# A change to a kernel

A Trainium2 kernel in raw Bass. Each change is traced through the code before it is run; then its result is given, and at the end why.

## The inputs

The reference program's inputs, by name, type and shape:

~~~text
L0_attn_inputs: float32 [8, 2048, 512]
L0_attn_W_rkv: float32 [512, 1536]
L0_attn_b_rkv: float32 [1536]
L0_attn_W_o: float32 [512, 512]
L0_attn_b_o: float32 [512]
L0_attn_nu_log: float32 [512]
L0_attn_gamma_log: float32 [512]
L0_ffn_W_r: float32 [512, 512]
L0_ffn_W_k: float32 [512, 512]
L0_ffn_W_v: float32 [512, 512]
L0_ffn_mu_r: float32 [512]
L0_ffn_mu_k: float32 [512]
~~~

## The kernel

This version passes the check below. Parts that the changes do not touch are left out, as marked.

~~~python
import math
from contextlib import ExitStack
import concourse.bass as bass
from concourse import mybir
F32 = mybir.dt.float32
F32R = mybir.dt.float32r
ALU = mybir.AluOpType
ACT = mybir.ActivationFunctionType
P = 128
H = 512
NC = H // P
TB = 512
NT = TB // P
HALF = TB // 2
HT = NT // 2
NH = 2
EPS_LN = 1e-5
EPS_DEN = 1e-6
class Step:
    def __init__(self, per_batch, s=None, batch=None, j=0, blocks=0):
        self.per_batch, self.batch, self.blocks = per_batch, batch, blocks
        self.s = s if batch is None else j
    def back(self, n):
        return Step(self.per_batch, self.s - n if self.batch is None else None, self.batch, self.s - n, self.blocks)
    def exists(self):
        return self.batch is not None or 0 <= self.s < self.blocks
    def first_of_batch(self):
        return self.s % self.per_batch == 0
    def first(self):
        return self.batch is None and self.s == 0
    def second(self):
        return self.batch is None and self.s == 1
    def last(self):
        return self.batch is None and self.s == self.blocks - 1
    def in_finale(self):
        return self.batch is None and self.s >= self.blocks - 2
    def block(self):
        return self.s if self.batch is None else self.batch * self.per_batch + self.s
    def count(self, per_step, n):
        if self.batch is None:
            v = per_step * self.s + n
            return v if v > 0 else None
        return self.batch * (per_step * self.per_batch) + (per_step * self.s + n)
def wait(eng, sem, value):
    if value is not None:
        eng.wait_ge(sem, value)
OTHERS = [("WO", 0, 4), ("T", 0, 4), ("K", 0, 4), ("R", 0, 2), ("V", 0, 2), ("R", 2, 2), ("V", 2, 2)]
SLOTS = [(name, first + i) for name, first, n in OTHERS for i in range(n)]
NBANK = 4
EXACT = (0, 3)
WARM = 7
KEY, VALUE, GATE = range(3)
ORDER = (KEY, GATE, VALUE)
FINALE = [(name, back, first + i, bank + i) for name, back, first, n, bank in [
    ("WO", 1, 0, 4, 0), ("T", 1, 0, 4, 0), ("K", 1, 0, 4, 0), ("WO", 0, 0, 4, 4), ("R", 1, 0, 2, 0), ("V", 1, 0, 2, 2),
    ("T", 0, 0, 4, 4), ("R", 1, 2, 2, 0), ("V", 1, 2, 2, 2), ("K", 0, 0, 4, 4), ("R", 0, 0, 4, 0), ("V", 0, 0, 4, 4)]
    for i in range(n)]
def slot_of(name, index):
    return SLOTS.index((name, index))
def finale_of(s, name, index):
    back = s.blocks - 1 - s.s
    return [n for n, use in enumerate(FINALE) if use[:3] == (name, back, index)][0]
def program(nc, xT, x, w_rkv, w_o, w_r, w_k, w_v, b_rkv, b_o, nu_log, gamma_log, mu_r, mu_k, out, seq):
# ... lines 64 to 70 left out
    with ExitStack() as ctx:
        def sb(name, shape, dt=F32):
            return ctx.enter_context(nc.sbuf_tensor(name, shape, dt))
        def sem(name):
            return ctx.enter_context(nc.semaphore(name))
        def split(name, shape):
            hi = sb(name + "_hi", shape, F32R)
            value = sb(name + "_f", shape, F32)
            size = 4 * math.prod(shape[1:])
            lo = nc.alloc_sbuf_tensor_at(name + "_lo", shape, F32R, offset=nc.sbuf_base - size)
            return hi, lo, value
        wrkv_at = math.ceil(nc.sbuf_base / P) * P
        wrkv_hi, wrkv_lo, wrkv_f = split("wrkv", [P, NC, 3, NC, P])
        wo_hi, wo_lo, wo_f = split("wo", [P, NC, H])
# ... lines 85 to 89 left out
        att_hi, att_lo, att_f = split("att", [P, NC, TB])
# ... lines 91 to 103 left out
        gate = sb("gate", [P, 2, TB])
        key = sb("key", [P, 2, TB])
        kv = sb("kv", [P, TB])
        u2 = sb("u2", [P, TB])
# ... lines 108 to 110 left out
        carry = sb("carry", [P, 2, NC])
# ... lines 112 to 117 left out
        gamma = sb("gamma", [P, NC])
# ... lines 119 to 128 left out
        bankA = [ctx.enter_context(nc.psum_tensor(f"bankA{i}", [P, TB], F32)) for i in range(NBANK)]
        bankB = [ctx.enter_context(nc.psum_tensor(f"bankB{i}", [P, 512], F32)) for i in range(NBANK)]
        def psum_of(s, name, index):
            if s.in_finale():
                bank = FINALE[finale_of(s, name, index)][3]
                return bankB[bank] if bank < NBANK else bankA[bank - NBANK]
            return bankB[slot_of(name, index) % NBANK]
        def inputs(s):
            return (xk_hi, x_first_low, xk_f) if s.first() else (x_hi, x_lo, x_f)
        def mixed_gate(s, half):
            return (xr_last_hi, xr_last_lo, xr_last_f) if s.last() and half else (xr_hi, xr_lo, xr_f)
        def mixed(s):
            return (x_hi, x_lo, x_f) if s.last() else (xk_hi, xk_lo, xk_f)
        def gate_rows(s, tile):
            return att_f[:, tile] if s.last() else t[:, tile % HT]
        def z_rows(s, tile):
            return z_last[:, :, tile * P:(tile + 1) * P] if s.last() else z[:, tile]
        def result_rows(s, tile):
            return att_f[:, tile] if s.last() else z[:, tile]
        def like_z(s, rows):
            return rows.rearrange("p (c n) -> p c n", c=NC) if s.last() else rows
# ... lines 150 to 154 left out
        w_lo_made = [sem(f"w_lo_made{i}") for i in range(4)]
# ... lines 156 to 165 left out
        ready = {n: sem(n + "_ready") for n in ("WO", "T", "R", "K", "V")}
        x_first = [sem(f"x_first{c}") for c in range(NC)]
        x_loaded = [sem(f"x_loaded{c}") for c in range(NC)]
        y_loaded = [sem(f"y_loaded{i}") for i in range(HT)]
        stored = [sem(f"stored{i}") for i in range(NT)]
        x_hi_made, x_lo_made, x_first_lo = sem("x_hi_made"), sem("x_lo_made"), sem("x_first_lo")
        att_hi_made, att_lo_made = sem("att_hi_made"), sem("att_lo_made")
        xk_hi_made, xk_lo_made = sem("xk_hi_made"), sem("xk_lo_made")
        xr_hi_made, xr_lo_made = sem("xr_hi_made"), sem("xr_lo_made")
        ka_hi_made, ka_lo_made = sem("ka_hi_made"), sem("ka_lo_made")
        key_exp, gate_exp, gate_plus1 = sem("key_exp"), sem("gate_exp"), sem("gate_plus1")
        kv_made, u2_scanned, u2_saved, den_made = sem("kv_made"), sem("u2_scanned"), sem("u2_saved"), sem("den_made")
        scale_made, rec_made = sem("scale_made"), sem("rec_made")
        u1_scanned, u1_saved, num_made, att_made = sem("u1_scanned"), sem("u1_saved"), sem("num_made"), sem("att_made")
# ... lines 180 to 193 left out
        def bank_free(eng, s, name, index):
            if s.in_finale():
# ... lines 196 to 198 left out
                if users:
                    what, back, i, _ = users[-1]
                    wait(eng, taken[what], Step(per_batch, s=blocks - 1 - back, blocks=blocks).count(NT, i + 1))
                elif bank < NBANK:
                    what, i = SLOTS[len(SLOTS) - NBANK + bank]
                    wait(eng, taken[what], Step(per_batch, s=blocks - 3, blocks=blocks).count(NT, i + 1))
                else:
                    group = 2 * NBANK + bank - NBANK
                    wait(eng, (key_exp, gate_exp, kv_made)[group % 3], s.count(NC, group // 3 + 1))
                return
            n = slot_of(name, index) - NBANK
# ... lines 210 to 215 left out
        W_WO, W_R, W_K, W_V = range(4)
        GATE_SCALE = 0.5
        def steps(eng, first_block, step, finale):
            first_block(Step(per_batch, s=0, blocks=blocks))
            for s in range(1, per_batch - 1):
                step(Step(per_batch, s=s, blocks=blocks))
            with eng.Fori(1, batches) as batch:
                for j in range(-1, per_batch - 1):
                    step(Step(per_batch, batch=batch, j=j, blocks=blocks))
            finale(Step(per_batch, s=blocks - 1, blocks=blocks))
# ... lines 226 to 228 left out
            def load(piece, loaded):
                _, _, value, source = piece
                sp.dma_start(value, source).then_inc(loaded, 16)
            def load_first(s):
                _, _, value = inputs(s)
                sp.dma_start(value[:, 0], xT[0, :, 0]).then_inc(x_first[0], 16)
                for c in range(1, NC):
                    sp.dma_start(value[:, c], xT[0, :, c]).then_inc(x_first[c], 16)
                load(w_A[1], wA_loaded[1])
                load(w_A[2], wA_loaded[2])
                for i in range(3, len(w_A)):
                    load(w_A[i], wA_loaded[i])
            def load_weight(i):
                if i == W_WO:
                    sp.dma_start(bo[:], b_o).then_inc(s_bo, 16)
                load(w_rest[i], w_loaded[i])
            def store(s, half):
                for tile in range(HT * half, HT * half + HT):
                    if not s.last() or tile < NT - 1:
                        sp.wait_ge(out_made, s.count(NT, tile + 1))
                    else:
                        sp.wait_ge(last_out, 1)
                    sp.dma_start(out_rows[s.block() * NT + tile], result_rows(s, tile)).then_inc(stored[tile], 16)
            def load_rows(s, half):
                for i in range(HT):
                    tile = HT * half + i
                    wait(sp, sum_begun, s.count(NT, tile - 1))
                    sp.dma_start(y[:, i], x_rows[s.block() * NT + tile]).then_inc(y_loaded[i], 16)
            def load_xT(s):
                if s.s != 1 or s.batch is not None:
                    sp.wait_ge(v_ready, s.back(1).count(NC, NC))
                for c in range(NC):
                    sp.dma_start(x_f[:, c], xT[s.block(), :, c]).then_inc(x_loaded[c], 16)
            def first_block(s):
                load_first(s)
                load_weight(W_WO)
                load_xT(s.back(-1))
                load_weight(W_K)
                load_rows(s, 0)
                load_weight(W_R)
                load_weight(W_V)
            def step(s):
                s1, s2 = s.back(1), s.back(2)
                load_rows(s1, 1)
                if s2.exists():
                    store(s2, 1)
                load_rows(s, 0)
                load_xT(s.back(-1))
                store(s1, 0)
            def finale(s):
                s1, s2 = s.back(1), s.back(2)
                load_rows(s1, 1)
                store(s2, 1)
                load_rows(s, 0)
                load_rows(s, 1)
                store(s1, 0)
                store(s1, 1)
                store(s, 0)
                store(s, 1)
# ... lines 288 to 291 left out
        def _(pool):
# ... lines 293 to 300 left out
            def weight_A_low(c, place):
                which = ORDER[place]
                pool.wait_ge(wA_hi_made[place if c == 0 else 2 + c], 1)
                if c in EXACT:
                    pool.wait_ge((k_ready, v_ready, r_ready)[which], c + 1)
                pool.tensor_tensor(wrkv_lo[:, c, which], wrkv_f[:, c, which], wrkv_hi[:, c, which], ALU.subtract)\
                    .then_inc(wA_lo_made[c], 1)
            def weight_low(i, c):
                hi, lo, value, _ = w_rest[i]
                pool.wait_ge(w_hi_made[i], 1)
                pool.tensor_tensor(lo[:, c], value[:, c], hi[:, c], ALU.subtract).then_inc(w_lo_made[i], 1)
            def x_low(s, c):
                pool.wait_ge(x_hi_made, s.count(NC, c + 1))
                hi, lo, value = inputs(s)
                pool.tensor_tensor(lo[:, c], value[:, c], hi[:, c], ALU.subtract).then_inc(x_lo_made, 1)
            def att(s, c):
                pool.wait_ge(num_made, s.count(NC, c + 1))
                pool.wait_ge(rec_made, s.count(NC, c + 1))
                pool.tensor_tensor(att_f[:, c], att_f[:, c], gate[:, c % 2], ALU.mult).then_inc(att_made, 1)
            def att_low(s, c):
                pool.wait_ge(att_hi_made, s.count(NC, c + 1))
                pool.tensor_tensor(att_lo[:, c], att_f[:, c], att_hi[:, c], ALU.subtract).then_inc(att_lo_made, 1)
            def inverse_std(s, which, half):
                tiles = slice(HT * half, HT * half + HT)
                n = HT
                pool.wait_ge(ln_mean[which], s.count(NT, HT * half + HT))
                pool.tensor_tensor(ve[:, which, tiles], mv[:, which, tiles, 1], eps_ln[:, 0:n], ALU.add)\
                    .then_inc(ln_var[which], 1)
                pool.tensor_tensor(shift[:, which, tiles], zero[:, 0:n, 0], mv[:, which, tiles, 0], ALU.subtract)\
                    .then_inc(ln_negated[which], 1)
                pool.wait_ge(ln_var[which], s.count(NH, half + 1))
                pool.tensor_tensor(rstd[:, which, tiles], ve[:, which, tiles], half_pow[:, 0:n], ALU.pow)\
                    .then_inc(ln_rstd[which], 1)
                pool.wait_ge(ln_negated[which], s.count(NH, half + 1))
                pool.wait_ge(ln_rstd[which], s.count(NH, half + 1))
                pool.tensor_tensor(shift[:, which, tiles], shift[:, which, tiles], rstd[:, which, tiles], ALU.mult)\
                    .then_inc(ln_shift[which], 1)
            def mixed_keys_low(s):
                for c in range(NC):
                    pool.wait_ge(xk_hi_made, s.count(NC, c + 1))
                    hi, lo, value = mixed(s)
                    pool.tensor_tensor(lo[:, c], value[:, c], hi[:, c], ALU.subtract).then_inc(xk_lo_made, 1)
            def mixed_gate_low(s, half):
                pool.wait_ge(xr_hi_made, s.count(NH, half + 1))
                hi, lo, value = mixed_gate(s, half)
                pool.tensor_tensor(lo[:], value[:], hi[:], ALU.subtract).then_inc(xr_lo_made, 1)
            def tile_factors(s, tile):
                one = slice(tile, tile + 1)
                pool.wait_ge(ln_mean[1], s.count(NT, tile + 1))
                pool.tensor_tensor(ve[:, 1, one], mv[:, 1, one, 1], eps_ln[:, 0:1], ALU.add).then_inc(ln_var[1], 1)
                pool.tensor_tensor(shift[:, 1, one], zero[:, 0:1, 0], mv[:, 1, one, 0], ALU.subtract)\
                    .then_inc(ln_negated[1], 1)
                pool.wait_ge(ln_var[1], s.count(NH, tile + 1))
                pool.tensor_tensor(rstd[:, 1, one], ve[:, 1, one], half_pow[:, 0:1], ALU.pow).then_inc(ln_rstd[1], 1)
                pool.wait_ge(ln_negated[1], s.count(NH, tile + 1))
                pool.wait_ge(ln_rstd[1], s.count(NH, tile + 1))
                pool.tensor_tensor(shift[:, 1, one], shift[:, 1, one], rstd[:, 1, one], ALU.mult).then_inc(ln_shift[1], 1)
            def last_factor(s):
                tile = NT - 1
                pool.wait_ge(last_var, 1)
                pool.tensor_tensor(rstd[:, 1, tile:NT], ve[:, 1, tile:NT], half_pow[:, 0:1], ALU.pow)\
                    .then_inc(last_rstd, 1)
            def tile_residual(s, tile):
                pool.wait_ge(o_made, s.count(NT, tile + 1))
                pool.tensor_tensor(like_z(s, result_rows(s, tile)), like_z(s, gate_rows(s, tile)), z_rows(s, tile),
                                   ALU.add).then_inc(y2_made, 1)
            def residual(s, half):
                for tile in range(HT * half, HT * half + HT):
                    tile_residual(s, tile)
            def first_block(s):
                weight_A_low(1, 0)
                weight_A_low(1, 1)
                weight_A_low(1, 2)
                weight_A_low(2, 0)
                weight_A_low(2, 1)
                weight_A_low(2, 2)
                att(s, 0)
                for c in range(NC):
                    weight_low(W_WO, c)
                att(s, 1)
                att_low(s, 0)
                for c in range(NC):
                    x_low(s.back(-1), c)
                att(s, 2)
                att_low(s, 1)
                att_low(s, 2)
                att(s, 3)
                att_low(s, 3)
                weight_A_low(3, 0)
                weight_A_low(3, 1)
                weight_A_low(3, 2)
            def step(s):
                s1, s2 = s.back(1), s.back(2)
                if s2.exists():
                    residual(s2, 1)
                    inverse_std(s2, 1, 1)
                inverse_std(s1, 0, 0)
                inverse_std(s1, 0, 1)
                if s1.first():
                    for c in range(NC):
                        weight_low(W_R, c)
                att(s, 0)
                if s1.first():
                    for c in range(NC):
                        weight_low(W_K, c)
                mixed_keys_low(s1)
                att(s, 1)
                att_low(s, 0)
                mixed_gate_low(s1, 0)
                att(s, 2)
                mixed_gate_low(s1, 1)
                if s1.first():
                    for c in range(NC):
                        weight_low(W_V, c)
                att_low(s, 1)
                residual(s1, 0)
                att_low(s, 2)
                inverse_std(s1, 1, 0)
                att(s, 3)
                att_low(s, 3)
# ... lines 421 to 452 left out
        def _(act):
            def x_high(s, c):
                if s.first():
                    act.wait_ge(x_first[c], 16)
                else:
                    act.wait_ge(x_loaded[c], s.count(16, 0))
                if s.batch is None and s.s == 1 and c == 0:
                    act.wait_ge(columns_written, WARM)
                if s.batch is not None or s.s > 1:
                    act.wait_ge(v_ready, s.back(1).count(NC, NC))
                hi, _, value = inputs(s)
                act.activation(hi[:, c], value[:, c], ACT.Copy).then_inc(x_hi_made, 1)
            def load_constants():
                _, _, value, source = w_A[0]
                act.dma_start(value, source).then_inc(wA_loaded[0], 16)
                act.dma_start(b_sb[:], b_rkv).then_inc(s_small, 16)
                for i, v in enumerate((nu_log, gamma_log, mu_r, mu_k)):
                    act.dma_start(vecs[:, i], v).then_inc(s_small, 16)
            def weight_A_high(i):
                hi, _, value, _ = w_A[i]
                act.wait_ge(wA_loaded[i], 16)
                act.activation(hi, value, ACT.Copy).then_inc(wA_hi_made[i], 1)
            def weight_high(i):
                hi, _, value, _ = w_rest[i]
                act.wait_ge(w_loaded[i], 16)
                if i == W_V:
                    act.activation(value, value, ACT.Copy, scale=GATE_SCALE).then_inc(wv_halved, 1)
                    act.wait_ge(wv_halved, 1)
                act.activation(hi, value, ACT.Copy).then_inc(w_hi_made[i], 1)
            def decay():
                act.wait_ge(s_small, 80)
                act.activation(nu[:], vecs[:, 0], ACT.Exp).then_inc(s_actc, 1)
                act.wait_ge(s_actc, 1)
                act.activation(lam[:], nu[:], ACT.Exp, scale=-1.0).then_inc(s_actc, 1)
            def gamma_exp():
                act.wait_ge(s_dvec, 1)
                act.activation(gamma[:], ngsum[:], ACT.Exp).then_inc(s_actc, 1)
            def exp_key(s, c):
                act.wait_ge(k_ready, s.count(NC, c + 1))
                if s.first() and c == 0:
                    act.wait_ge(s_small, 80)
                wait(act, scale_made, s.count(NC, c - 1))
                act.activation(key[:, c % 2], bankA[(3 * c) % NBANK][:], ACT.Exp, bias=b_sb[:, 0, c:c + 1])\
                    .then_inc(key_exp, 1)
            def exp_gate(s, c):
                act.wait_ge(r_ready, s.count(NC, c + 1))
                if s.first() and c == 0:
                    act.wait_ge(s_dvec, 3)
                wait(act, att_made, s.count(NC, c - 1))
                act.activation(gate[:, c % 2], bankA[(3 * c + 1) % NBANK][:], ACT.Exp, bias=neg_br[:, c:c + 1],
                               scale=-1.0).then_inc(gate_exp, 1)
                act.wait_ge(gate_exp, s.count(NC, c + 1))
                act.activation(gate[:, c % 2], gate[:, c % 2], ACT.Copy, bias=1.0).then_inc(gate_plus1, 1)
            def att_high(s, c):
                act.wait_ge(att_made, s.count(NC, c + 1))
                act.activation(att_hi[:, c], att_f[:, c], ACT.Copy).then_inc(att_hi_made, 1)
            def copy_zT(s):
                act.wait_ge(s_col0, s.count(1, 1))
                for c in range(NC):
                    act.wait_ge(ready["T"], s.count(NT, c + 1))
                    act.activation(zT[:, c, 1:TB + 1], psum_of(s, "T", c)[:], ACT.Copy).then_inc(zT_copied, 1)
            def previous_keys(s):
                if s.last() or s.first():
                    act.wait_ge(v_ready, s.count(NC, NC))
                else:
                    wait(act, ready["V"], s.count(NT, 0))
                _, _, value = mixed(s)
                for c in range(NC):
                    act.wait_ge(zT_copied, s.count(NC, c + 1))
                    act.activation(value[:, c], zT[:, c, 0:TB], ACT.Copy, scale=om_mu[:, 1, c:c + 1])\
                        .then_inc(xk_scaled, 1)
            def previous_gate(s, half):
                act.wait_ge(zT_copied, s.count(NC, NC))
                if not (s.last() and half):
                    wait(act, ready["R"], s.count(NT, HT * half))
                _, _, value = mixed_gate(s, half)
                for c in range(NC):
                    act.activation(value[:, c], zT[:, c, HALF * half:HALF * half + HALF], ACT.Copy,
                                   scale=om_mu[:, 0, c:c + 1]).then_inc(xr_scaled, 1)
            def normalise_sum(s, half):
                act.wait_ge(ln_shift[0], s.count(NH, half + 1))
                for tile in range(HT * half, HT * half + HT):
                    if not s.last():
                        wait(act, stored[tile], s.back(1).count(16, 16))
                    act.activation(z_rows(s, tile), like_z(s, psum_of(s, "WO", tile)[:]), ACT.Identity,
                                   bias=shift[:, 0, tile:tile + 1], scale=rstd[:, 0, tile:tile + 1]).then_inc(z_made, 1)
            def tile_normalise(s, tile):
                act.wait_ge(ln_shift[1], s.count(NH, tile + 1))
                act.activation(result_rows(s, tile), result_rows(s, tile), ACT.Identity,
                               bias=shift[:, 1, tile:tile + 1], scale=rstd[:, 1, tile:tile + 1]).then_inc(out_made, 1)
            def normalise_result(s, half):
                act.wait_ge(ln_shift[1], s.count(NH, half + 1))
                for tile in range(HT * half, HT * half + HT):
                    act.activation(result_rows(s, tile), result_rows(s, tile), ACT.Identity,
                                   bias=shift[:, 1, tile:tile + 1], scale=rstd[:, 1, tile:tile + 1])\
                        .then_inc(out_made, 1)
            def mixed_keys_high(s):
                hi, _, value = mixed(s)
                for c in range(NC):
                    act.wait_ge(xk_made, s.count(NC, c + 1))
                    act.activation(hi[:, c], value[:, c], ACT.Copy).then_inc(xk_hi_made, 1)
            def mixed_gate_high(s, half):
                act.wait_ge(xr_made, s.count(NH * NC, NC * half + NC))
                hi, _, value = mixed_gate(s, half)
                act.activation(hi[:], value[:], ACT.Copy).then_inc(xr_hi_made, 1)
            def last_column(s):
                act.wait_ge(xk_made, s.count(NC, NC))
                act.wait_ge(xr_made, s.count(NH * NC, NH * NC))
                if s.back(-1).first_of_batch():
                    act.activation(zT[:, :, 0:1], zero[:], ACT.Copy).then_inc(s_col0, 1)
                else:
                    act.activation(zT[:, :, 0:1], zT[:, :, TB:TB + 1], ACT.Copy).then_inc(s_col0, 1)
            def tanh(s, half):
                for tile in range(HT * half, HT * half + HT):
                    act.wait_ge(ready["R"], s.count(NT, tile + 1))
                    if s.last():
                        act.wait_ge(ready["WO"], s.count(NT, NT))
                    else:
                        wait(act, y2_made, s.count(NT, tile - 1))
                    act.activation(gate_rows(s, tile), psum_of(s, "R", tile)[:], ACT.Tanh, scale=0.5)\
                        .then_inc(tanh_made, 1)
# ... lines 574 to 614 left out
            def step(s):
                s1, s2 = s.back(1), s.back(2)
                exp_key(s, 0)
                exp_key(s, 1)
                exp_gate(s, 0)
                if s2.exists():
                    normalise_result(s2, 1)
                normalise_sum(s1, 0)
                normalise_sum(s1, 1)
                exp_gate(s, 1)
                copy_zT(s1)
                previous_keys(s1)
                mixed_keys_high(s1)
                exp_key(s, 2)
                exp_gate(s, 2)
                previous_gate(s1, 0)
                mixed_gate_high(s1, 0)
                att_high(s, 0)
                exp_key(s, 3)
                key_square(s1, 0)
                key_square(s1, 1)
                key_square(s1, 2)
                key_square(s1, 3)
                previous_gate(s1, 1)
                exp_gate(s, 3)
                mixed_gate_high(s1, 1)
                tanh(s1, 0)
                att_high(s, 1)
                att_high(s, 2)
                for c in range(NC):
                    x_high(s.back(-1), c)
                last_column(s1)
                tanh(s1, 1)
                normalise_result(s1, 0)
                att_high(s, 3)
# ... lines 650 to 701 left out
        def _(dve):
            def weight_A_low(c, place):
                which = ORDER[place]
                dve.wait_ge(wA_hi_made[place if c == 0 else 2 + c], 1)
                if c in EXACT:
                    dve.wait_ge((k_ready, v_ready, r_ready)[which], c + 1)
                dve.tensor_tensor(wrkv_lo[:, c, which], wrkv_f[:, c, which], wrkv_hi[:, c, which], ALU.subtract)\
                    .then_inc(wA_lo_made[c], 1)
            def x_low(s, c):
                dve.wait_ge(x_hi_made, s.count(NC, c + 1))
                hi, lo, value = inputs(s)
                dve.tensor_tensor(lo[:, c], value[:, c], hi[:, c], ALU.subtract)\
                    .then_inc(x_first_lo if s.first() else x_lo_made, 1)
            def zero_operand():
                dve.memset(x_hi[:, 0].bitcast(F32), 0.0).then_inc(zeroed, 1)
            def constants():
                dve.wait_ge(s_small, 80)
                dve.tensor_tensor(ngsum[:], vecs[:, 0], vecs[:, 1], ALU.add).then_inc(s_dvec, 1)
                dve.tensor_scalar(neg_br[:], b_sb[:, 2], -1.0, None, ALU.mult).then_inc(s_dvec, 1)
                dve.tensor_scalar(om_mu[:], vecs[:, 2:4], -1.0, 1.0, ALU.mult, ALU.add).then_inc(s_dvec, 1)
            def gamma_minus1():
                dve.wait_ge(s_actc, 3)
                dve.tensor_scalar(gamma[:], gamma[:], -1.0, None, ALU.add).then_inc(s_dvec, 1)
                dve.wait_ge(s_dvec, 4)
            def state(s, which, c):
                return 0.0 if s.first_of_batch() else carry[:, which, c:c + 1]
            def denominator(s, c):
                lam_c = lam[:, c:c + 1].to_broadcast([P, TB])
                dve.wait_ge(key_exp, s.count(NC, c + 1))
                wait(dve, u2_saved, s.count(NC, c))
                wait(dve, den_made, s.count(NC, c))
                dve.tensor_tensor_scan(u2[:], lam_c, key[:, c % 2], state(s, 1, c), ALU.mult, ALU.add)\
                    .then_inc(u2_scanned, 1)
                dve.wait_ge(v_ready, s.count(NC, c + 1))
                wait(dve, num_made, s.count(NC, c))
                dve.scalar_tensor_tensor(out=kv[:], in0=bankA[(3 * c + 2) % NBANK][:], scalar=b_sb[:, 1, c:c + 1],
                                         in1=key[:, c % 2], op0=ALU.add, op1=ALU.mult).then_inc(kv_made, 1)
                dve.wait_ge(u2_scanned, s.count(NC, c + 1))
                dve.tensor_copy(carry[:, 1, c:c + 1], u2[:, TB - 1:TB]).then_inc(u2_saved, 1)
                dve.wait_ge(kv_made, s.count(NC, c + 1))
                dve.scalar_tensor_tensor(out=key[:, c % 2], in0=key[:, c % 2], scalar=gamma[:, c:c + 1], in1=u2[:],
                                         op0=ALU.mult, op1=ALU.add).then_inc(den_made, 1)
                dve.wait_ge(den_made, s.count(NC, c + 1))
                dve.wait_ge(gate_plus1, s.count(NC, c + 1))
                dve.scalar_tensor_tensor(out=gate[:, c % 2], in0=key[:, c % 2], scalar=EPS_DEN, in1=gate[:, c % 2],
                                         op0=ALU.add, op1=ALU.mult).then_inc(scale_made, 1)
                dve.wait_ge(scale_made, s.count(NC, c + 1))
                dve.reciprocal(gate[:, c % 2], gate[:, c % 2]).then_inc(rec_made, 1)
            def numerator(s, c):
                lam_c = lam[:, c:c + 1].to_broadcast([P, TB])
                wait(dve, ready["WO"], s.back(1).count(NT, NT))
                dve.wait_ge(kv_made, s.count(NC, c + 1))
                wait(dve, u1_saved, s.count(NC, c))
                dve.tensor_tensor_scan(att_f[:, c], lam_c, kv[:], state(s, 0, c), ALU.mult, ALU.add)\
                    .then_inc(u1_scanned, 1)
                dve.wait_ge(u1_scanned, s.count(NC, c + 1))
                dve.tensor_copy(carry[:, 0, c:c + 1], att_f[:, c, TB - 1:TB]).then_inc(u1_saved, 1)
                dve.wait_ge(u1_saved, s.count(NC, c + 1))
                dve.scalar_tensor_tensor(out=att_f[:, c], in0=kv[:], scalar=gamma[:, c:c + 1], in1=att_f[:, c],
                                         op0=ALU.mult, op1=ALU.add).then_inc(num_made, 1)
            def statistics(s, which, half, rows, made):
                tiles = range(HT * half, HT * half + HT)
                for tile in tiles:
                    dve.wait_ge(made, s.count(NT, tile + 1))
                    dve.bn_stats(st[:, which, tile], rows(s, tile)).then_inc(ln_stats[which], 1)
                dve.wait_ge(ln_stats[which], s.count(NT, tiles.stop))
                dve.memset(held[:], 0.0)
                for tile in tiles:
                    dve.bn_aggr(mv[:, which, tile], st[:, which, tile]).then_inc(ln_mean[which], 1)
            def begin_sum(s, half):
                for tile in range(HT * half, HT * half + HT):
                    dve.wait_ge(y_loaded[tile % HT], s.count(32, 16 * (tile // HT) + 16))
                    if s.first() and tile == 0:
                        dve.wait_ge(s_bo, 16)
                    bank_free(dve, s, "WO", tile)
                    if s.first():
                        dve.wait_ge(columns_written, WARM)
                    dve.tensor_tensor(psum_of(s, "WO", tile)[:], y[:, tile % HT], bo[:], ALU.add).then_inc(sum_begun, 1)
            def sum_rows(s, tile):
                return psum_of(s, "WO", tile)[:]
            def mix_keys(s):
                _, _, value = mixed(s)
                for c in range(NC):
                    dve.wait_ge(xk_scaled, s.count(NC, c + 1))
                    dve.scalar_tensor_tensor(out=value[:, c], in0=zT[:, c, 1:TB + 1], scalar=vecs[:, 3, c:c + 1],
                                             in1=value[:, c], op0=ALU.mult, op1=ALU.add).then_inc(xk_made, 1)
            def mix_gate(s, half):
                _, _, value = mixed_gate(s, half)
                for c in range(NC):
                    dve.wait_ge(xr_scaled, s.count(NH * NC, NC * half + c + 1))
                    dve.scalar_tensor_tensor(out=value[:, c], in0=zT[:, c, HALF * half + 1:HALF * half + HALF + 1],
                                             scalar=vecs[:, 2, c:c + 1], in1=value[:, c], op0=ALU.mult, op1=ALU.add)\
                        .then_inc(xr_made, 1)
            def key_low(s, d):
                dve.wait_ge(sq_made, s.count(NT, d + 1))
                dve.tensor_tensor(ka_lo[:, d], ka_f[:, d], ka_hi[:, d], ALU.subtract).then_inc(ka_lo_made, 1)
            def last_rows(s):
# ... lines 799 to 802 left out
                dve.scalar_tensor_tensor(out=rows, in0=rows, scalar=1.0, in1=psum_of(s, "V", tile)[:],
                                         op0=ALU.add, op1=ALU.mult).then_inc(last_gated, 1)
                dve.wait_ge(last_gated, 1)
                dve.tensor_tensor(like_z(s, rows), like_z(s, rows), z_rows(s, tile), ALU.add).then_inc(last_sum, 1)
                dve.wait_ge(last_sum, 1)
                dve.bn_stats(st[:, 1, tile], rows).then_inc(last_stats, 1)
                dve.wait_ge(last_stats, 1)
                dve.bn_aggr(mv[:, 1, tile], st[:, 1, tile]).then_inc(last_mean, 1)
                dve.wait_ge(last_mean, 1)
                dve.tensor_scalar(ve[:, 1, tile:NT], mv[:, 1, tile:NT, 1], EPS_LN, None, ALU.add).then_inc(last_var, 1)
                dve.wait_ge(last_rstd, 1)
                dve.tensor_scalar(rows, rows, mv[:, 1, tile, 0:1], rstd[:, 1, tile:NT], ALU.subtract, ALU.mult)\
                    .then_inc(last_out, 1)
            def tile_gated(s, tile):
                rows = gate_rows(s, tile)
                dve.wait_ge(ready["V"], s.count(NT, tile + 1))
                dve.wait_ge(tanh_made, s.count(NT, tile + 1))
                dve.scalar_tensor_tensor(out=rows, in0=rows, scalar=1.0, in1=psum_of(s, "V", tile)[:],
                                         op0=ALU.add, op1=ALU.mult).then_inc(o_made, 1)
            def tile_statistics(s, tile):
                dve.wait_ge(y2_made, s.count(NT, tile + 1))
                dve.bn_stats(st[:, 1, tile], result_rows(s, tile)).then_inc(ln_stats[1], 1)
                dve.wait_ge(ln_stats[1], s.count(NT, tile + 1))
                dve.bn_aggr(mv[:, 1, tile], st[:, 1, tile]).then_inc(ln_mean[1], 1)
            def gated_values(s, half):
                for tile in range(HT * half, HT * half + HT):
                    dve.wait_ge(ready["V"], s.count(NT, tile + 1))
                    dve.wait_ge(tanh_made, s.count(NT, tile + 1))
                    rows = gate_rows(s, tile)
                    dve.scalar_tensor_tensor(out=rows, in0=rows, scalar=1.0, in1=psum_of(s, "V", tile)[:],
                                             op0=ALU.add, op1=ALU.mult).then_inc(o_made, 1)
            def first_block(s):
                zero_operand()
                for c in range(NC):
                    x_low(s, c)
                constants()
                gamma_minus1()
                denominator(s, 0)
                numerator(s, 0)
                denominator(s, 1)
                numerator(s, 1)
                weight_A_low(0, 0)
                weight_A_low(0, 1)
                weight_A_low(0, 2)
                denominator(s, 2)
                numerator(s, 2)
                denominator(s, 3)
                numerator(s, 3)
            def step(s):
                s1, s2 = s.back(1), s.back(2)
                if s2.exists():
                    gated_values(s2, 1)
                begin_sum(s1, 0)
                begin_sum(s1, 1)
                denominator(s, 0)
                if s2.exists():
                    statistics(s2, 1, 1, result_rows, y2_made)
                statistics(s1, 0, 0, sum_rows, ready["WO"])
                statistics(s1, 0, 1, sum_rows, ready["WO"])
                numerator(s, 0)
                denominator(s, 1)
                mix_keys(s1)
                mix_gate(s1, 0)
                numerator(s, 1)
                denominator(s, 2)
                key_low(s1, 0)
                numerator(s, 2)
                key_low(s1, 1)
                key_low(s1, 2)
                key_low(s1, 3)
                mix_gate(s1, 1)
                denominator(s, 3)
                gated_values(s1, 0)
                statistics(s1, 1, 0, result_rows, y2_made)
                for c in range(NC):
                    x_low(s.back(-1), c)
                numerator(s, 3)
            def finale(s):
                s1, s2 = s.back(1), s.back(2)
                gated_values(s2, 1)
                begin_sum(s1, 0)
                begin_sum(s1, 1)
                denominator(s, 0)
                statistics(s2, 1, 1, result_rows, y2_made)
                statistics(s1, 0, 0, sum_rows, ready["WO"])
                statistics(s1, 0, 1, sum_rows, ready["WO"])
                numerator(s, 0)
                denominator(s, 1)
                mix_keys(s1)
                mix_gate(s1, 0)
                numerator(s, 1)
                denominator(s, 2)
                numerator(s, 2)
                denominator(s, 3)
                numerator(s, 3)
                begin_sum(s, 0)
                begin_sum(s, 1)
                key_low(s1, 0)
                key_low(s1, 1)
                key_low(s1, 2)
                key_low(s1, 3)
# ... lines 904 to 926 left out
        def _(pe):
            def project(s, c, place):
# ... lines 929 to 932 left out
                m %= 3 * NC
                wait(pe, (key_exp, gate_exp, kv_made)[m % 3], of.count(NC, m // 3 + 1))
                bank = bankA[n % NBANK]
                hi, lo, value = inputs(s)
                if s.first() and c in EXACT:
                    pe.wait_ge(wA_loaded[place if c == 0 else 2 + c], 16)
                elif s.first() or s.second() and c in EXACT:
                    pe.wait_ge(wA_lo_made[c], place + 1)
                for h in range(NC):
# ... lines 942 to 950 left out
                    else:
                        pe.matmul(bank[:], w_hi, hi[:, h], start=(h == 0), stop=False)
                        pe.matmul(bank[:], w_hi, lo[:, h], start=False, stop=False)
                        last = pe.matmul(bank[:], w_lo, hi[:, h], start=False, stop=(h == NC - 1))
                last.then_inc((k_ready, v_ready, r_ready)[which], 1)
            def write_columns():
                pe.wait_ge(zeroed, 1)
                for i in range(WARM):
                    pe.matmul(bankB[i % NBANK][:], x_hi[:, 0, 0:P], x_hi[:, 0], start=True, stop=True)\
                        .then_inc(columns_written, 1)
            def rows_product(s, name, index, a_hi, a_lo, tokens_at, w_hi, w_lo, begun=False):
                bank = psum_of(s, name, index)
                for c in range(NC):
                    hi, lo = a_hi[:, c, tokens_at:tokens_at + P], a_lo[:, c, tokens_at:tokens_at + P]
                    pe.matmul(bank[:], hi, w_hi[:, c], start=(c == 0 and not begun), stop=False, skip_group_check=begun)
                    pe.matmul(bank[:], hi, w_lo[:, c], start=False, stop=False, skip_group_check=begun)
                    last = pe.matmul(bank[:], lo, w_hi[:, c], start=False, stop=(c == NC - 1), skip_group_check=begun)
                last.then_inc(ready[name], 1)
            def attention_out(s, half):
                for tile in range(HT * half, HT * half + HT):
                    pe.wait_ge(sum_begun, s.count(NT, tile + 1))
                    if tile == 0:
                        pe.wait_ge(att_lo_made, s.count(NC, NC))
                    if s.first():
                        pe.wait_ge(w_lo_made[W_WO], NC)
                    rows_product(s, "WO", tile, att_hi, att_lo, tile * P, wo_hi, wo_lo, begun=True)
            def transposes(s):
                pe.wait_ge(z_made, s.count(NT, NT))
                if s.first():
                    pe.wait_ge(s_id, 2)
                for c in range(NC):
                    bank_free(pe, s, "T", c)
                    for tile in range(NT):
                        rows = z_last[:, c, tile * P:(tile + 1) * P] if s.last() else z[:, tile, c * P:(c + 1) * P]
                        last = pe.transpose(psum_of(s, "T", c)[:, tile * P:(tile + 1) * P], rows, ident[:])
                    last.then_inc(ready["T"], 1)
            def receptance(s, half):
                hi, lo, _ = mixed_gate(s, half)
                for i in range(HT):
                    bank_free(pe, s, "R", HT * half + i)
                    pe.wait_ge(xr_lo_made, s.count(NH, half + 1))
                    if s.first():
                        pe.wait_ge(w_lo_made[W_R], NC)
                    rows_product(s, "R", HT * half + i, hi, lo, i * P, wr_hi, wr_lo)
            def keys(s):
                if s.first():
                    pe.wait_ge(w_lo_made[W_K], NC)
                for d in range(NC):
                    bank_free(pe, s, "K", d)
                    bank, cols = psum_of(s, "K", d), slice(d * P, (d + 1) * P)
                    hi, lo, _ = mixed(s)
                    for c in range(NC):
# ... lines 1003 to 1006 left out
                        last = pe.matmul(bank[:], wk_lo[:, c, cols], hi[:, c], start=False, stop=(c == NC - 1))
                    last.then_inc(ready["K"], 1)
            def values(s, half):
                for i in range(HT):
                    tile = HT * half + i
                    bank_free(pe, s, "V", tile)
                    pe.wait_ge(ka_lo_made, s.count(NT, NT))
                    if s.first():
                        pe.wait_ge(w_lo_made[W_V], NC)
                    rows_product(s, "V", tile, ka_hi, ka_lo, tile * P, wv_hi, wv_lo)
            def first_block(s):
                write_columns()
                for c in range(NC):
                    for place in range(3):
                        project(s, c, place)
            def step(s):
                s1 = s.back(1)
                project(s, 0, 0)
                project(s, 0, 1)
                project(s, 0, 2)
                project(s, 1, 0)
                attention_out(s1, 0)
                attention_out(s1, 1)
                project(s, 1, 1)
                project(s, 1, 2)
                project(s, 2, 0)
                transposes(s1)
                project(s, 2, 1)
                project(s, 2, 2)
                project(s, 3, 0)
                keys(s1)
                project(s, 3, 1)
                receptance(s1, 0)
                project(s, 3, 2)
                values(s1, 0)
                receptance(s1, 1)
                values(s1, 1)
# ... lines 1044 to 1074 left out
def kernel(**inputs):
# ... lines 1076 to 1084 left out
    def by_input(m):
        return np.asarray(m).reshape(NC, P, H).transpose(1, 0, 2)
    def by_channel(v):
        return np.asarray(v).reshape(NC, P).T
# ... lines 1089 to 1103 left out
    for name, a in arrays.items():
        a = np.ascontiguousarray(a)
        sent[f"in_{name}"] = a
        aps.append(nc.dram_tensor(f"in_{name}", a.shape, mybir.dt.from_np(a.dtype), kind="ExternalInput").ap())
    out = nc.dram_tensor("out", (tokens, Hx), F32, kind="ExternalOutput").ap()
# ... lines 1109 to 1112 left out
~~~

## The check

Each version is built for the chip and then run in the instruction-level simulator with its race detector on. The run must end, and the outputs must be finite and agree with the reference within bounds. A version can fail by a data race, a semaphore race, a deadlock, NaN or inf, wrong values, a read of memory that it has not written, or a refusal by the build. The simulator fills memory that was never written with NaN and refuses most reads of bytes that still belong to an earlier tile. The race detector takes semaphore waits and drains, with what follows from them, as order. Queue order serves between TensorE's matmuls and transposes, except in the row-tile case below; on another engine it does not order a compute instruction's write after an earlier compute instruction's read, whatever the distance. It also counts as data races, when nothing orders them, two engines on one PSUM bank and 32-partition quadrant, reads included; two matmuls from different row tiles of one tiling mode into one bank and quadrant; and two Pool instructions in which different Q7 cores both read or both write the same 16 partitions, the cores being counted from each operand's start partition. A wait on an engine's compute instruction covers its earlier compute instructions. Most reads of SBUF or PSUM bytes last written under another tensor's name are refused, padding included.

## Change 1, to the kernel above

~~~diff
--- before.py
+++ after.py
@@ -47,7 +47,7 @@
 OTHERS = [("WO", 0, 4), ("T", 0, 4), ("K", 0, 4), ("R", 0, 2), ("V", 0, 2), ("R", 2, 2), ("V", 2, 2)]
 SLOTS = [(name, first + i) for name, first, n in OTHERS for i in range(n)]
 NBANK = 4
-EXACT = (0, 3)
+EXACT = (3,)
 WARM = 7
 KEY, VALUE, GATE = range(3)
 ORDER = (KEY, GATE, VALUE)
@@ -491,7 +491,8 @@
                 act.wait_ge(k_ready, s.count(NC, c + 1))
                 if s.first() and c == 0:
                     act.wait_ge(s_small, 80)
-                wait(act, scale_made, s.count(NC, c - 1))
+                wait(act, den_made, s.count(NC, c - 1))
+                wait(act, kv_made, s.count(NC, c - 1))
                 act.activation(key[:, c % 2], bankA[(3 * c) % NBANK][:], ACT.Exp, bias=b_sb[:, 0, c:c + 1])\
                     .then_inc(key_exp, 1)
             def exp_gate(s, c):
@@ -728,25 +729,26 @@
             def denominator(s, c):
                 lam_c = lam[:, c:c + 1].to_broadcast([P, TB])
                 dve.wait_ge(key_exp, s.count(NC, c + 1))
-                wait(dve, u2_saved, s.count(NC, c))
-                wait(dve, den_made, s.count(NC, c))
+                wait(dve, scale_made, s.count(NC, c))
                 dve.tensor_tensor_scan(u2[:], lam_c, key[:, c % 2], state(s, 1, c), ALU.mult, ALU.add)\
                     .then_inc(u2_scanned, 1)
+                dve.wait_ge(u2_scanned, s.count(NC, c + 1))
+                dve.tensor_copy(carry[:, 1, c:c + 1], u2[:, TB - 1:TB]).then_inc(u2_saved, 1)
+                dve.wait_ge(u2_saved, s.count(NC, c + 1))
+                dve.scalar_tensor_tensor(out=u2[:], in0=key[:, c % 2], scalar=gamma[:, c:c + 1], in1=u2[:],
+                                         op0=ALU.mult, op1=ALU.add).then_inc(den_made, 1)
+                dve.wait_ge(den_made, s.count(NC, c + 1))
+                dve.wait_ge(gate_plus1, s.count(NC, c + 1))
+                dve.scalar_tensor_tensor(out=gate[:, c % 2], in0=u2[:], scalar=EPS_DEN, in1=gate[:, c % 2],
+                                         op0=ALU.add, op1=ALU.mult).then_inc(scale_made, 1)
+                dve.wait_ge(scale_made, s.count(NC, c + 1))
+                dve.reciprocal(gate[:, c % 2], gate[:, c % 2]).then_inc(rec_made, 1)
+            def product(s, c):
                 dve.wait_ge(v_ready, s.count(NC, c + 1))
+                dve.wait_ge(key_exp, s.count(NC, c + 1))
                 wait(dve, num_made, s.count(NC, c))
                 dve.scalar_tensor_tensor(out=kv[:], in0=bankA[(3 * c + 2) % NBANK][:], scalar=b_sb[:, 1, c:c + 1],
                                          in1=key[:, c % 2], op0=ALU.add, op1=ALU.mult).then_inc(kv_made, 1)
-                dve.wait_ge(u2_scanned, s.count(NC, c + 1))
-                dve.tensor_copy(carry[:, 1, c:c + 1], u2[:, TB - 1:TB]).then_inc(u2_saved, 1)
-                dve.wait_ge(kv_made, s.count(NC, c + 1))
-                dve.scalar_tensor_tensor(out=key[:, c % 2], in0=key[:, c % 2], scalar=gamma[:, c:c + 1], in1=u2[:],
-                                         op0=ALU.mult, op1=ALU.add).then_inc(den_made, 1)
-                dve.wait_ge(den_made, s.count(NC, c + 1))
-                dve.wait_ge(gate_plus1, s.count(NC, c + 1))
-                dve.scalar_tensor_tensor(out=gate[:, c % 2], in0=key[:, c % 2], scalar=EPS_DEN, in1=gate[:, c % 2],
-                                         op0=ALU.add, op1=ALU.mult).then_inc(scale_made, 1)
-                dve.wait_ge(scale_made, s.count(NC, c + 1))
-                dve.reciprocal(gate[:, c % 2], gate[:, c % 2]).then_inc(rec_made, 1)
             def numerator(s, c):
                 lam_c = lam[:, c:c + 1].to_broadcast([P, TB])
                 wait(dve, ready["WO"], s.back(1).count(NT, NT))
@@ -838,15 +840,19 @@
                 constants()
                 gamma_minus1()
                 denominator(s, 0)
+                product(s, 0)
                 numerator(s, 0)
                 denominator(s, 1)
+                product(s, 1)
                 numerator(s, 1)
                 weight_A_low(0, 0)
                 weight_A_low(0, 1)
                 weight_A_low(0, 2)
                 denominator(s, 2)
+                product(s, 2)
                 numerator(s, 2)
                 denominator(s, 3)
+                product(s, 3)
                 numerator(s, 3)
             def step(s):
                 s1, s2 = s.back(1), s.back(2)
@@ -855,16 +861,19 @@
                 begin_sum(s1, 0)
                 begin_sum(s1, 1)
                 denominator(s, 0)
+                product(s, 0)
                 if s2.exists():
                     statistics(s2, 1, 1, result_rows, y2_made)
                 statistics(s1, 0, 0, sum_rows, ready["WO"])
                 statistics(s1, 0, 1, sum_rows, ready["WO"])
                 numerator(s, 0)
                 denominator(s, 1)
+                product(s, 1)
                 mix_keys(s1)
                 mix_gate(s1, 0)
                 numerator(s, 1)
                 denominator(s, 2)
+                product(s, 2)
                 key_low(s1, 0)
                 numerator(s, 2)
                 key_low(s1, 1)
@@ -872,6 +881,7 @@
                 key_low(s1, 3)
                 mix_gate(s1, 1)
                 denominator(s, 3)
+                product(s, 3)
                 gated_values(s1, 0)
                 statistics(s1, 1, 0, result_rows, y2_made)
                 for c in range(NC):
@@ -883,17 +893,21 @@
                 begin_sum(s1, 0)
                 begin_sum(s1, 1)
                 denominator(s, 0)
+                product(s, 0)
                 statistics(s2, 1, 1, result_rows, y2_made)
                 statistics(s1, 0, 0, sum_rows, ready["WO"])
                 statistics(s1, 0, 1, sum_rows, ready["WO"])
                 numerator(s, 0)
                 denominator(s, 1)
+                product(s, 1)
                 mix_keys(s1)
                 mix_gate(s1, 0)
                 numerator(s, 1)
                 denominator(s, 2)
+                product(s, 2)
                 numerator(s, 2)
                 denominator(s, 3)
+                product(s, 3)
                 numerator(s, 3)
                 begin_sum(s, 0)
                 begin_sum(s, 1)
~~~

### Trace

1. The diff by hunk.
 - `EXACT = (0, 3)` becomes `(3,)`. It is read in both `weight_A_low` functions and in `project`, and touches semaphores `wA_loaded`, `wA_lo_made[0]`, `k_ready`, `v_ready`, `r_ready`.
 - `exp_key`: the wait on `scale_made` becomes waits on `den_made` and `kv_made`, both at `s.count(NC, c - 1)`, before `key[:, c % 2]` is written.
 - `denominator`: the scan into `u2` now waits on `scale_made`. The carry copy, the sum into `u2` instead of `key`, the scale and the reciprocal now come before kv. The kv product moves to a new `product`.
 - `first_block`, `step` and `finale` on DVE: `product(s, c)` follows each `denominator(s, c)`.

2. `exp_key`, buffer `key` [P, 2, TB]. Its readers for chunk c are the scan, the sum `in0=key[:, c % 2]` and kv's `in1`. First block, c=0 and c=1: counts -1 and 0 give None, so no wait. c=2: `den_made` >= 1 and `kv_made` >= 1, the last two readers of chunk 0; the sum itself follows `u2_scanned`. Middle step s=5, c=0: 19, i.e. chunk 2 of s=4, the previous user of slot 0. Last step has the same arithmetic. Nobody writes `key` on DVE any more, so the slot is covered by those two waits.

3. `u2`, one buffer. Does the scan of chunk c overwrite it too early? Readers of chunk c-1 are the carry copy, the sum and the scale operation. The new wait `scale_made` >= 4s+c covers the last, and the sum had waited for `u2_saved` while the scale operation waited for `den_made`. c=1 of block 0: `scale_made` >= 1. The in-place sum reads u2 after `u2_scanned` and `u2_saved`, so its write also follows the copy. The state operand `carry[:, 1, c:c+1]` was written a block ago and `u2_saved` was waited for then; its rewrite follows `u2_scanned`. No pair is left unordered here.

4. `kv`: `product` waits on `v_ready`, `key_exp` and `num_made` >= 4s+c. Readers of the old kv are the u1 scan and the numerator sum; `num_made` stands behind both, since the sum waits for `u1_saved`. `numerator` waits for `kv_made`. Operands are one PSUM tensor, one SBUF tensor and a [P, 1] scalar, as before, which is within the Trainium skill's PSUM rule of at most one VectorE tensor input from PSUM.

5. Does delaying kv behind `gate_plus1` tie a knot with the PE in a steady step? `bankA` uses run in order n = 3c + place, each waiting on the use four earlier. Gate c (n = 3c+1) waits for m = 3c-3, `key_exp` of c-1. Value c waits for m = 3c-2, `gate_exp` of c-1. Key c waits for m = 3c-4, `kv_made` of c-2. Gate c never waits for kv of c, so `denominator(s, c)` can reach its gate. For c=0, ACT runs `exp_key(s, 0)`, `exp_key(s, 1)`, `exp_gate(s, 0)`. The second needs `project(s, 1, 0)`, whose n=3 waits for m=-1, kv of the previous block's chunk 3, already issued. `den_made` and `kv_made` >= 4s are also previous-block values. `attention_out` before `project(s, 1, 1)` needs `sum_begun`, made before `denominator(s, 0)`. `transposes` lies before `project(s, 2, 1)`; DVE's statistics come before `denominator(s, 1)`. That reordering brings no cycle by the printed lines.

6. Now `EXACT` in `project`. The printed lines are
 `if s.first() and c in EXACT: pe.wait_ge(wA_loaded[place if c == 0 else 2 + c], 16)` and
 `elif s.first() or s.second() and c in EXACT: pe.wait_ge(wA_lo_made[c], place + 1)`.
 At s=0, c=0, place=0 the old code took the first branch: only the loaded weight was needed. With (3,), `c in EXACT` is false, `s.first()` is true, and the PE waits for `wA_lo_made[0]` >= 1 before its first product. Who increments `wA_lo_made[0]`?

7. Pool's `first_block` calls `weight_A_low` with c = 1, 2 and 3 only. DVE's `first_block` has `weight_A_low(0, 0)`, `(0, 1)`, `(0, 2)`, still after `denominator(s, 1)`, `product(s, 1)`, `numerator(s, 1)`; they are context lines in the hunk. So DVE must pass `denominator(s, 0)` first. Its first instruction is `dve.wait_ge(key_exp, s.count(NC, c + 1))`, with the value 4*0+1 = 1.

8. `key_exp` is incremented in `exp_key`, whose first line for c=0 is `act.wait_ge(k_ready, 1)`. `k_ready` is incremented at the end of `project` by `last.then_inc((k_ready, v_ready, r_ready)[which], 1)`. PE issues `write_columns()` then `project(s, 0, 0)` in `first_block`, in queue order, and `ORDER[0]` is KEY. The circle is:
 - PE: `wA_lo_made[0]` >= 1, needs DVE past chunk 1.
 - DVE: `key_exp` >= 1, needs ACT.
 - ACT: `k_ready` >= 1, needs PE's held product.
 All three counters are 0 at that point.

9. Could an unseen line break the circle? `project` is partly left out (lines 929-932, 942-950), and so are `key_square` and ACT's `first_block`. The held wait itself is printed before the `for h` loop. An unseen fourth increment of `wA_lo_made[0]` cannot be excluded by reading, but the DVE calls already supply exactly the three (place + 1 up to 3) that the old second-block wait used. The Pool and DVE `first_block` bodies are printed whole. ACT has no printed `weight_A_low`.

10. Other uses of `EXACT`. Inside `weight_A_low(0, ·)` the wait on the ready semaphores vanishes, harmless since the bodies still wait for `wA_hi_made`. For c=3 nothing changes: PE waits for the load in block 0, and Pool's low parts, made after `k_ready` >= 4 and the like, are awaited in the second step. Chunks 1 and 2 keep Pool's low parts, and these are not behind the held PE in Pool's queue, but the PE never gets to them.

11. Weighing. The `denominator` split, `key` reuse and `u2` reuse are ordered by waits found in steps 2 to 5. The change of the `EXACT` constant leaves the low weight of chunk 0 produced after two chunks of work that need chunk 0's product. This is met on every schedule, at the first projection of block 0, before any output. The forecast is a deadlock between PE, ACT and DVE.

Verdict before the run: it deadlocks (chance of passing: 3 in 100).

### Result

The version deadlocked.

~~~text
DeadlockException: Deadlock detected!
simulate(): machine quiescent with 8 timeline(s) still parked — deadlock:
  Core 0: DVE waits for ACT, ACT waits for PE, PE waits for DVE.
  The program has branches, so an instruction said to be still to come may never run.
  Core 0: DVE is stuck at I-2576 (TensorScalarPtr, kernel.py:733): key_exp (Sem176) is 0 and must be >= 1. ACT I-1250 (Activation, kernel.py:496) would add 1, but comes 1 instruction after I-1249, where ACT is stuck; 31 more instructions would add to it.
  Core 0: ACT is stuck at I-1249 (EventSemaphore, just before kernel.py:496): k_ready (Sem136) is 0 and must be >= 1. PE I-4266 (Matmult, kernel.py:968) would add 1, but comes 12 instructions after I-4251, where PE is stuck; 31 more instructions would add to it.
  Core 0: PE is stuck at I-4251 (EventSemaphore, just before kernel.py:966): wA_lo_made0 (Sem112) is 0 and must be >= 1. DVE I-2619 (TensorTensor, kernel.py:709) would add 1, but comes 24 instructions after I-2576, where DVE is stuck; 2 more instructions would add to it.
  Core 0: SP is stuck at I-87 (DMACopy, kernel.py:256): sum_begun (Sem189) is 0 and must be >= 1. DVE I-2673 (TensorTensor, kernel.py:781) would add 1, but comes 54 instructions after I-2576, where DVE is stuck; 31 more instructions would add to it.
  Core 0: PL is stuck at I-513 (EventSemaphore, just before kernel.py:319): num_made (Sem187) is 0 and must be >= 1. DVE I-2594 (TensorScalarPtr, kernel.py:762) would add 1, but comes 10 instructions after I-2576, where DVE is
~~~

## Trying a fix

Trace step 8 found this circle: PE I-4251 lacks `wA_lo_made0` >= 1 from DVE I-2619, 24 instructions behind I-2576; DVE needs ACT's `key_exp`, ACT needs PE's `k_ready`. `EXACT = (3,)` set it off; restoring chunk 0 supplies the loaded-weight wait.

~~~diff
--- before.py
+++ after.py
@@ -48,5 +48,5 @@
 SLOTS = [(name, first + i) for name, first, n in OTHERS for i in range(n)]
 NBANK = 4
-EXACT = (3,)
+EXACT = (0, 3)
 WARM = 7
 KEY, VALUE, GATE = range(3)
~~~

With chunk 0 back in `EXACT`, PE's first product waits for `wA_loaded` alone, so `k_ready` and `key_exp` can advance; the low weights return to the second step. The split of `denominator` and the reuse of `u2` stay. The remaining risk is a fault the deadlock hid: kv now follows `gate_plus1`, and ACT's first block and finale are left out. The printed waits order every reuse, so a pass is likely. Chance of passing: 92 in 100.

The patched version passed the check.

The run confirms the cure: the first projection goes through, and no second fault showed behind the deadlock (the patched version was not run on a chip). The patch takes back the change to `EXACT` and with it, as far as the printed `else` branch tells (lines 942-950 are left out), chunk 0's split product in the first block. The forecast overstates two things: "waits for `wA_loaded` alone" leaves out `write_columns`, which first waits for `zeroed`, and "order every reuse" guesses at `bankA`, whose lines 929-932 are left out.

## Why change 1 failed

A queue that stops at a wait cannot reach its later instructions, so a circle of queues, each held for a later instruction of the next with no other supplier, stands still on every schedule. The rule comes from the code and the message; the Trainium skill's page "Debugging Trainium Hangs" names an unsatisfiable set of semaphore waits as a cause, so a chip would hang too (not run). Before the change, `c in EXACT` let chunk 0 start from the loaded weight.

The trace in hindsight. The forecast of a deadlock was right; steps 6 to 8 decided it.

Step 10 calls the lost ready waits harmless "since the bodies still wait for `wA_hi_made`". That covers ACT's read only. `split` places `lo` over the bytes just allocated for `value`, so the low write also has to follow any PE read of `wrkv_f`. Under `(3,)` the printed wait of step 6 on `wA_lo_made[0]` puts each of chunk 0's products in the first block after that write, so the loss is harmless, but the step's reason alone does not show it.

Step 5 rests on left-out lines of `project` for the distance of four, and the failing run stopped too early to test it. The patched version keeps the split of `denominator` and passed, so no cycle arose from kv's later place. Step 9's doubt is settled: the message counts three increments still to come, which are the three DVE calls of step 7, and those stand behind DVE's stop.

To carry over. When an edit, here to `EXACT`, moves a wait from one producer to another, find the new producer's place in its queue and check that nothing ahead of it needs, even through other queues, what the waiting instruction or one behind it makes.
